# Tail of a pairwise-interaction kernel: column grouping of the final q accumulation, its hand-off from the tensor engine to the vector engine, and the closing column sum

A Trainium2 kernel in raw Bass, reviewed for correctness before it was run.

## The reference

~~~python
import numpy as np
import jax
import jax.numpy as jnp
def _softmax(x, axis=-1):
    return jax.nn.softmax(x, axis=axis)
def _gelu(x):
    return jax.nn.gelu(x, approximate=True)
def _silu(x):
    return jax.nn.silu(x)
def _sigmoid(x):
    return jax.nn.sigmoid(x)
def _layernorm(x, axis=-1, eps=1e-05):
    m = jnp.mean(x, axis=axis, keepdims=True)
    v = jnp.var(x, axis=axis, keepdims=True)
    return (x - m) / jnp.sqrt(v + eps)
def _scatter_add(tgt, idx, src, axis=0):
    return tgt.at[idx].add(src)
def _segment_sum(src, seg, n):
    return jax.ops.segment_sum(src, seg, n)
kernel_name = 'mk_rec_standalone_d1_rec_r8_704400'
def setup_inputs(seed: int=0):
    np.random.seed(seed)
    _w = jnp.asarray
    def _rec_inputs():
        import jax
        import jax.numpy as jnp
        _rk = jax.random.key(seed)
        r_inputs = -0.00103678 + 1.00048 * jax.random.normal(jax.random.fold_in(_rk, 1), (512, 40, 16), jnp.float32)
        return r_inputs
    r_inputs = _rec_inputs()
    def _L0_rec_setup():
        import jax, jax.numpy as jnp
        import numpy as np
        B, M, D = (256, 40, 16)
        UNITS = [100, 100, 100]
        W_SCALE = 0.05
        key = jax.random.key(seed)
        ks = jax.random.split(key, 6)
        inputs = jax.random.normal(ks[0], (B, M, D), dtype=jnp.float32)
        W0 = jax.random.normal(ks[1], (M, M, UNITS[0]), dtype=jnp.float32) * W_SCALE
        W1 = jax.random.normal(ks[2], (M, UNITS[0], UNITS[1]), dtype=jnp.float32) * W_SCALE
        W2 = jax.random.normal(ks[3], (M, UNITS[1], UNITS[2]), dtype=jnp.float32) * W_SCALE
        b0 = jnp.zeros((UNITS[0],), dtype=jnp.float32)
        b1 = jnp.zeros((UNITS[1],), dtype=jnp.float32)
        b2 = jnp.zeros((UNITS[2],), dtype=jnp.float32)
        lin_w = jax.random.normal(ks[4], (sum(UNITS), 1), dtype=jnp.float32) * W_SCALE
        lin_b = jnp.zeros((1,), dtype=jnp.float32)
        return {'inputs': inputs, 'W0': W0, 'W1': W1, 'W2': W2, 'b0': b0, 'b1': b1, 'b2': b2, 'lin_w': lin_w, 'lin_b': lin_b}
    _L0_rec_all = _L0_rec_setup()
    _L0_rec_in = {k: v for k, v in _L0_rec_all.items() if k in ('W0', 'W1', 'W2', 'b0', 'b1', 'b2', 'lin_w', 'lin_b')}
    del _L0_rec_all
    return {'r_inputs': r_inputs, 'L0_rec_W0': _L0_rec_in['W0'], 'L0_rec_W1': _L0_rec_in['W1'], 'L0_rec_W2': _L0_rec_in['W2'], 'L0_rec_b0': _L0_rec_in['b0'], 'L0_rec_b1': _L0_rec_in['b1'], 'L0_rec_b2': _L0_rec_in['b2'], 'L0_rec_lin_w': _L0_rec_in['lin_w'], 'L0_rec_lin_b': _L0_rec_in['lin_b']}
def reference(r_inputs, L0_rec_W0, L0_rec_W1, L0_rec_W2, L0_rec_b0, L0_rec_b1, L0_rec_b2, L0_rec_lin_w, L0_rec_lin_b):
    import jax
    import jax.numpy as jnp
    def _L0_rec_ref(inputs, W0, W1, W2, b0, b1, b2, lin_w, lin_b):
        import jax, jax.numpy as jnp
        import numpy as np
        B, M, D = (256, 40, 16)
        UNITS = [100, 100, 100]
        W_SCALE = 0.05
        Ws = [W0, W1, W2]
        bs = [b0, b1, b2]
        base = inputs
        curr = base
        logit = []
        for Wk, bk in zip(Ws, bs):
            z = jnp.einsum('bid,bjd->bdij', base, curr)
            curr = jnp.einsum('bdij,ijh->bhd', z, Wk) + bk[None, :, None]
            logit.append(curr)
        pooled = jnp.sum(jnp.concatenate(logit, axis=1), axis=-1)
        out = pooled @ lin_w + lin_b
        return out
    y = _L0_rec_ref(r_inputs, L0_rec_W0, L0_rec_W1, L0_rec_W2, L0_rec_b0, L0_rec_b1, L0_rec_b2, L0_rec_lin_w, L0_rec_lin_b)
    return y
_drawn_inputs = setup_inputs
def setup_inputs(seed=0):
    import zlib
    import numpy as np
    out = dict(_drawn_inputs(seed))
    spreads = {'L0_rec_b0': (0.0, 0.1), 'L0_rec_b1': (0.0, 0.292), 'L0_rec_b2': (0.0, 0.294)}
    factors = {}
    for name, (base, spread) in spreads.items():
        noise = np.random.default_rng([zlib.crc32(name.encode()), seed]).standard_normal(out[name].shape)
        drawn = base * np.exp(spread * noise) if base else spread * noise
        out[name] = jnp.asarray(drawn.astype(out[name].dtype))
    for name, factor in factors.items():
        out[name] = (out[name] * factor).astype(out[name].dtype)
    return out
~~~

## The kernel before

This version failed with a data race:

~~~text
PsumBankConflict: PSUM bank conflict (core 0): DVE READ(q_ps1) and the earlier PE WRITE(q_ps1) both use PSUM bank 7, partitions 0-31, and nothing orders them: the earlier instruction is PE instruction #732 and engine DVE is only synchronized with PE instructions through #729. Two engines may not access one 2048-byte PSUM bank within the same 32-partition quadrant at the same time, reads included and whether or not their bytes overlap (here partitions 0-100 on PE and 0-100 on DVE): the bank is one single-ported RAM per partition and the hardware does not arbitrate. On trn2 the NEFF runs to completion and NRT reports TRAINIUM_NC_ERROR_TYPE_PSUM_COLLISION (NRT_EXEC_COMPLETED_WITH_ERR, code 1004), a colliding read can return corrupted data and a colliding Activation or DVE write is mostly dropped; measured for every pairing of a PE write, an Activation read or write and a DVE read or write in one block, clean across quadrants and across banks. Order the two with a semaphore wait, or put them on different banks. (neuron-cc's scheduler fences such pairs, in a pass concourse does not run; Tile serializes the accesses to each PSUM bank.)
Prior Instruction I-1275 :  PE Matmult out=[dt.float32@q_ps1_set+768:[[1024, 101], [1, 256]]] in=[dt.float32r@z_low_set+14080:[[14336, 123], [1, 256]], dt.float32r@wq_high_set+606:[[707, 123], [1, 101]]] start_tensor_calc=False stop_tensor_calc=True tile_size=(128, 128) tile_position=(0, 0)  update:S[last_q_done]++1
[cut]
~~~

~~~python
from contextlib import ExitStack
import concourse.bass as bass
from concourse import mybir
B, M, D = 512, 40, 16
H = 100
F = M + 1
J = H + 1
T = 3
C = (F // 2 + 1) // T
K = T * F
U = D // 2
N = 2 * B
NCH = U * C
SLOTS = 2 * C
GATHER_AT = 3
LAG = 8
BODY = 2 * C
GI = 5
NG = M // GI + 1
DR = 64
DW = F + 2 + 3 * (C - 1)
SEL = (1, 2, 3, 5, 6, 8)
W1_CUTS = (0, 2, 4, 6, NG)
SMALL = DR + H + 3 + 128 + T * (C - 1)
LOW_AT = 64
XS = LOW_AT + F + 1
WARM, WARM_2 = 30, 4
WQ_AT = (9, 10)
GATHER = [(side, t, i0, n) for i0, n in ((0, 32), (32, F - 32)) for t in range(T) for side in range(2)]
POOL_GATHERS = 3
VP = 4
VK = M // VP
WC_CUTS = (0, 1, 3, C)
LAST_COLUMNS = (slice(0, B), slice(B, B + B // 2), slice(B + B // 2, N))
WQ_CUTS = (0, 2, C)
def build(nc, xa, xw, w0_pairs, w1x, w2h, small, out):
    fp32, f32r = mybir.dt.float32, mybir.dt.float32r
    ALU, ACT = mybir.AluOpType, mybir.ActivationFunctionType
    with ExitStack() as ctx:
        def sb(name, shape, dt=fp32):
            return ctx.enter_context(nc.sbuf_tensor(name, shape, dt))
        def sem(name):
            return ctx.enter_context(nc.semaphore(name))
        z_high = sb("z_high", [128, SLOTS, N], f32r)
        z_low = sb("z_low", [128, SLOTS, N], f32r)
        xb_z = sb("xb_z", [128, C, N])
        x_a = sb("x_a", [128, 2, N])
        wc_high = sb("wc_high", [128, C * J], f32r)
        wc_low = sb("wc_low", [128, C * J], f32r)
        wq_high = sb("wq_high", [128, C * J], f32r)
        wq_low = sb("wq_low", [128, C * J], f32r)
        pair_sb = sb("pair_sb", [128, 2, C * J])
        w2_d = sb("w2_d", [112, F * J])
        w1_post = sb("w1_post", [112, F * J])
        v_kh = sb("v_kh", [H, M])
        small_sb = sb("small_sb", [112, SMALL])
        select_r = sb("select_r", [XS, 128 + T * (C - 1)], f32r)
        const_sb = sb("const_sb", [1, 1])
        ones = sb("ones", [J, 1])
        warm_sb = sb("warm_sb", [128, B], mybir.dt.bfloat16)
        acc = sb("acc", [J, N])
        out_sb = sb("out_sb", [1, B])
        v_sb = small_sb[0:J, 0:DR]
        lw3_rows = small_sb[0:H, DR:DR + H]
        lw3, b2 = (small_sb[0:H, DR + H + i:DR + H + i + 1] for i in range(2))
        linb = small_sb[0:1, DR + H + 2:DR + H + 3]
        select_sb = small_sb[0:XS, DR + H + 3:]
        x_split = z_high[:, SLOTS - 1, :]
        c1_sb = [w1_post[0:J, i * N:(i + 1) * N] for i in range(2)]
        prod = w1_post[0:J, 2 * N:3 * N]
        c1_ps = [ctx.enter_context(nc.psum_tensor(f"c1_ps{i}", [128, N], fp32)) for i in range(2)]
        q_ps = [ctx.enter_context(nc.psum_tensor(f"q_ps{i}", [128, N], fp32)) for i in range(2)]
        sel_ps = dict(zip(SEL, (c1_ps[1], c1_ps[0], c1_ps[1], q_ps[0], q_ps[1], q_ps[0])))
        const_ps = q_ps[0][0:1, 0:1]
        warm_ps = q_ps[1][:, 0:B]
        d_ps = [t[:, h * B:(h + 1) * B] for t in (q_ps[1], q_ps[0]) for h in range(2)]
        out_ps = c1_ps[0][0:1, 0:B]
        d_dram = nc.dram_tensor("d_dram", [DR, DW * J], fp32, kind="Internal")
        xb_loaded = [sem(f"xb_loaded{c}") for c in range(C)]
        xa_loaded = [sem(f"xa_loaded{i}") for i in range(2)]
        w0_loaded = sem("w0_loaded")
        w1_loaded = [sem(f"w1_loaded{i}") for i in range(len(W1_CUTS) - 1)]
        w2_loaded = [sem(f"w2_loaded{i}") for i in range(VP)]
        small_loaded, selected = sem("small_loaded"), sem("selected")
        d_stored = sem("d_stored")
        dpair_loaded = [sem("dpair_loaded_sp"), sem("dpair_loaded_pool")]
        out_stored = sem("out_stored")
        w2_scaled, w2_scaled_pool = sem("w2_scaled"), sem("w2_scaled_pool")
        v_summed, v_copied = sem("v_summed"), sem("v_copied")
        const_done = sem("const_done")
        const_copied = sem("const_copied")
        dgroup_done, dgroup_copied = sem("dgroup_done"), sem("dgroup_copied")
        wc_sums, wc_highs, wc_ready = sem("wc_sums"), sem("wc_highs"), sem("wc_ready")
        wq_sums, wq_highs, wq_ready = sem("wq_sums"), sem("wq_highs"), sem("wq_ready")
        filled, equals_cleared = sem("filled"), sem("equals_cleared")
        z_done, high_done, low_done = sem("z_done"), sem("high_done"), sem("low_done")
        c1_done, c1_psum_free, c1_copied = sem("c1_done"), sem("c1_psum_free"), sem("c1_copied")
        z_slots_free, q_psum_free = sem("z_slots_free"), sem("q_psum_free")
        xa_high, xa_split = sem("xa_high"), sem("xa_split")
        acc_done = sem("acc_done")
        last_q_done = sem("last_q_done")
        last_done, total_done, out_ready = sem("last_done"), sem("total_done"), sem("out_ready")
        block = ctx.enter_context(nc.Block())
        def w2_piece(i):
            return w2_d[0:H, i * VK * H:(i + 1) * VK * H].rearrange("h (k g) -> h k g", g=H)
        lw3_piece = lw3_rows.unsqueeze(1).to_broadcast([H, VK, H])
        def d_rows(row, column, n, chunks, row_step, chunk_step):
            return bass.AP(tensor=d_dram, offset=(row * DW + column) * J,
                           ap=[[row_step * J, n], [chunk_step * J, chunks], [1, J]])
        def gather_d(eng, pieces, loaded):
            eng.wait_ge(equals_cleared, 1)
            eng.wait_ge(d_stored, 16 * 4)
            for side, t, i0, n in pieces:
                p, a, b = F * t + i0, i0 - t + 2, i0 + 2
                c0 = 1 if side == 1 and t == 0 else 0
                src = d_rows(a, b, n, C, DW + 1, T) if side == 0 else d_rows(b + T * c0, a, n, C - c0, DW + 1, T * DW)
                eng.dma_start(pair_sb[p:p + n, side, c0 * J:].rearrange("p (c j) -> p c j", j=J), src
                              ).then_inc(loaded, 16)
        @block.sync
        def _(sp):
            def load_xa(u, par):
                sp.dma_start(x_a[:, par, :], xa[:, bass.ds(u * N, N)]).then_inc(xa_loaded[par], 16)
            def load_xb(u, c):
                sp.dma_start(xb_z[:, c, :], xw[T * c:T * c + 128, bass.ds(u * N, N)]).then_inc(xb_loaded[c], 16)
            def load_w0():
                sp.dma_start(pair_sb[:, :, :], w0_pairs).then_inc(w0_loaded, 16)
            def load_w2(i):
                cols = slice(i * VK * H, (i + 1) * VK * H)
                sp.dma_start(w2_d[:, cols], w2h[:, cols]).then_inc(w2_loaded[i], 16)
            def load_w1(i):
                cols = slice(W1_CUTS[i] * GI * J, min(W1_CUTS[i + 1] * GI, F) * J)
                sp.dma_start(w1_post[:, cols], w1x[:, cols]).then_inc(w1_loaded[i], 16)
            sp.dma_start(small_sb[:, :], small).then_inc(small_loaded, 16)
            for i in range(VP):
                load_w2(i)
            load_xa(0, 0)
            load_xb(0, 0)
            for i in range(len(W1_CUTS) - 1):
                load_w1(i)
            load_w0()
            def store_d(column, i, n, rows=DR):
                sp.dma_start(d_dram[0:rows, column * J:(column + n) * J], w2_d[0:rows, i * J:(i + n) * J]
                             ).then_inc(d_stored, 16)
            load_xb(0, 4)
            sp.wait_ge(dgroup_copied, 4)
            store_d(2, 0, 4 * GI)
            store_d(F + 2, 0, T * (C - 1), 48)
            load_xa(1, 1)
            sp.wait_ge(dgroup_copied, NG)
            store_d(2 + 4 * GI, 4 * GI, F - 4 * GI)
            store_d(0, F - 2, 2)
            for c in range(C):
                if c == GATHER_AT:
                    gather_d(sp, GATHER[:-POOL_GATHERS], dpair_loaded[0])
                if C + c not in SEL:
                    sp.wait_ge(low_done, c + 1)
                    load_xb(1, c)
            with sp.Fori(0, U // 2 - 1) as it:
                for par in range(2):
                    u = it * 2 + (2 + par)
                    sp.wait_ge(z_done, (it * 2 + (1 + par)) * C)
                    load_xa(u, par)
                    for c in range(C):
                        sp.wait_ge(low_done, (it * 2 + (1 + par)) * C + (c + 1))
                        load_xb(u, c)
            sp.wait_ge(out_ready, 1)
            sp.dma_start(out, out_sb[:, :]).then_inc(out_stored, 16)
            sp.wait_ge(out_stored, 16)
        @block.vector
        def _(dve):
            def scale_w2(i):
                dve.wait_ge(w2_loaded[i], 16)
                nc.vector.tensor_tensor(w2_piece(i), w2_piece(i), lw3_piece, ALU.mult).then_inc(w2_scaled, 1)
            def sum_v(i, scaled, n):
                dve.wait_ge(scaled, n)
                nc.vector.tensor_reduce(out=v_kh[:, i * VK:(i + 1) * VK], in_=w2_piece(i), op=ALU.add,
                                        axis=mybir.AxisListType.X).then_inc(v_summed, 1)
            def form(it, m):
                u, c = divmod(m, C)
                dve.wait_ge(xa_loaded[u % 2], it * 16 + 16 * (u // 2 + 1))
                if m in SEL:
                    dve.wait_ge(selected, SEL.index(m) + 1)
                    x_b = sel_ps[m][0:K, :]
                else:
                    dve.wait_ge(xb_loaded[c], it * 32 + 16 * (u + 1 - sum(k % C == c for k in SEL)))
                    x_b = xb_z[0:K, c, :]
                nc.vector.tensor_tensor(xb_z[0:K, c, :], x_a[0:K, u % 2, :], x_b, ALU.mult).then_inc(z_done, 1)
            def split(it, m):
                c = m % C
                dve.wait_ge(high_done, it * BODY + (m + 1))
                dve.wait_ge(z_slots_free, it * BODY + (m + 1))
                nc.vector.tensor_tensor(z_low[0:K, m % SLOTS, :], xb_z[0:K, c, :],
                                        z_high[0:K, m % SLOTS, :].bitcast(fp32), ALU.subtract).then_inc(low_done, 1)
            def product(it, u):
                dve.wait_ge(z_slots_free, it * BODY + (SLOTS + C * (u + 1)))
                dve.wait_ge(c1_copied, it * 2 + (u + 1))
                dve.wait_ge(acc_done, it * 2 + (u + 1))
                nc.vector.tensor_tensor(prod, q_ps[u % 2][0:J, :], c1_sb[u % 2], ALU.mult).then_inc(q_psum_free, 1)
                dve.wait_ge(q_psum_free, it * 2 + (u + 3))
                nc.vector.tensor_tensor(acc[:, :], acc[:, :], prod, ALU.add).then_inc(acc_done, 1)
            def last_product(cols):
                nc.vector.tensor_tensor(prod[:, cols], q_ps[1][0:J, cols], c1_sb[1][:, cols],
                                        ALU.mult).then_inc(last_done, 1)
            def steps(it, m0):
                for m in range(m0, m0 + BODY):
                    form(it, m)
                    if m > 0:
                        if m >= 20 and (m - 20) % C == 0:
                            product(it, (m - 20) // C)
                        split(it, m - 1)
            dve.wait_ge(small_loaded, 16)
            scale_w2(0)
            sum_v(0, w2_scaled, 1)
            scale_w2(1)
            sum_v(1, w2_scaled, 2)
            scale_w2(3)
            sum_v(2, w2_scaled_pool, 1)
            sum_v(3, w2_scaled, 3)
            steps(0, 0)
            with dve.Fori(0, NCH // BODY - 1) as it:
                steps(it, BODY)
            split(0, NCH - 1)
            product(0, U - 2)
            dve.wait_ge(acc_done, U)
            nc.vector.tensor_tensor(acc[:, 0:B], acc[:, 0:B], acc[:, B:N], ALU.add).then_inc(acc_done, 1)
            dve.wait_ge(c1_copied, U)
            dve.wait_ge(acc_done, U)
            for i, cols in enumerate(LAST_COLUMNS):
                dve.wait_ge(last_q_done, i + 1)
                last_product(cols)
        @block.scalar
        def _(act):
            def round_high(it, m):
                act.wait_ge(z_done, it * BODY + (m + 1))
                act.wait_ge(z_slots_free, it * BODY + (m + 1))
                nc.scalar.activation(z_high[0:K, m % SLOTS, :], xb_z[0:K, m % C, :], ACT.Copy).then_inc(high_done, 1)
            def copy_c1(it, u):
                act.wait_ge(c1_done, it * 2 + (u + 1))
                if u >= 1:
                    act.wait_ge(q_psum_free, it * 2 + (u + 1))
                nc.scalar.activation(c1_sb[u % 2], c1_ps[u % 2][0:J, :], ACT.Copy).then_inc(c1_copied, 1)
                act.wait_ge(c1_copied, it * 2 + (u + 1))
                act.sem_inc(c1_psum_free, 1)
            def copy_v():
                act.wait_ge(v_summed, VP)
                nc.scalar.activation(v_sb[0:H, 0:1], v_kh[:, M - 1:M], ACT.Copy)
                nc.scalar.activation(v_sb[0:H, 2:2 + M], v_kh[:, :], ACT.Copy)
                nc.scalar.activation(v_sb[0:H, F + 2:DR], v_kh[:, 0:DR - F - 2], ACT.Copy).then_inc(v_copied, 1)
            def copy_d(g):
                n = (GI if g < NG - 1 else 1) * J
                act.wait_ge(dgroup_done, g + 1)
                nc.scalar.activation(w2_d[0:DR, g * GI * J:g * GI * J + n], d_ps[g % 4][0:DR, 0:n],
                                     ACT.Copy).then_inc(dgroup_copied, 1)
            def weights_high(i, cuts, sums, high, highs):
                cols = slice(cuts[i] * J, cuts[i + 1] * J)
                act.wait_ge(sums, i + 1)
                nc.scalar.activation(high[0:K, cols], pair_sb[0:K, 0, cols], ACT.Copy).then_inc(highs, 1)
            act.wait_ge(const_done, 1)
            nc.scalar.activation(const_sb[:, :], const_ps, ACT.Identity, bias=linb,
                                 scale=float(D)).then_inc(const_copied, 1)
            nc.scalar.activation(select_r[:, :], select_sb, ACT.Copy)
            act.wait_ge(xa_loaded[0], 16)
            nc.scalar.activation(x_split[0:XS], x_a[0:XS, 0, :], ACT.Copy).then_inc(xa_high, 1)
            copy_v()
            round_high(0, 0)
            copy_d(0)
            round_high(0, 1)
            for g in range(1, 4):
                copy_d(g)
            round_high(0, 2)
            copy_d(4)
            weights_high(0, WC_CUTS, wc_sums, wc_high, wc_highs)
            copy_d(5)
            round_high(0, 3)
            copy_d(6)
            copy_d(7)
            copy_d(8)
            weights_high(1, WC_CUTS, wc_sums, wc_high, wc_highs)
            round_high(0, 4)
            weights_high(2, WC_CUTS, wc_sums, wc_high, wc_highs)
            act.wait_ge(dgroup_copied, NG)
            for m in range(5, BODY):
                if m == SEL[-1]:
                    act.wait_ge(z_done, SEL[-1] + 1)
                    act.sem_inc(q_psum_free, 2)
                    act.sem_inc(c1_psum_free, 2)
                if m == 20 - LAG:
                    copy_c1(0, 0)
                for i in range(len(WQ_CUTS) - 1):
                    if WQ_AT[i] == m:
                        weights_high(i, WQ_CUTS, wq_sums, wq_high, wq_highs)
                round_high(0, m)
            with act.Fori(0, NCH // BODY - 1) as it:
                for m in range(BODY, 2 * BODY):
                    if (m - 20 + LAG) % C == 0:
                        copy_c1(it, (m - 20 + LAG) // C)
                    round_high(it, m)
            copy_c1(0, U - 1)
            act.wait_ge(total_done, 1)
            nc.scalar.activation(out_sb[:, :], out_ps, ACT.Identity, bias=const_sb[0:1, 0:1]).then_inc(out_ready, 1)
        @block.gpsimd
        def _(pool):
            nc.gpsimd.memset(ones[:, :], 1.0)
            nc.gpsimd.memset(warm_sb[:, :], 0.0).then_inc(filled, 1)
            nc.gpsimd.memset(acc[:, :], 0.0).then_inc(acc_done, 1)
            nc.gpsimd.sem_inc(z_slots_free, SLOTS)
            def weights(cuts, high, low, sums, highs, ready):
                for i in range(len(cuts) - 1):
                    cols = slice(cuts[i] * J, cuts[i + 1] * J)
                    nc.gpsimd.tensor_tensor(pair_sb[0:K, 0, cols], pair_sb[0:K, 0, cols], pair_sb[0:K, 1, cols],
                                            ALU.add).then_inc(sums, 1)
                    low_half(i, cuts, high, low, highs, ready)
            def low_half(i, cuts, high, low, highs, ready):
                cols = slice(cuts[i] * J, cuts[i + 1] * J)
                pool.wait_ge(highs, i + 1)
                nc.gpsimd.tensor_tensor(low[0:K, cols], pair_sb[0:K, 0, cols], high[0:K, cols].bitcast(fp32),
                                        ALU.subtract).then_inc(ready, 1)
            pool.wait_ge(small_loaded, 16)
            pool.wait_ge(w2_loaded[2], 16)
            nc.gpsimd.tensor_tensor(w2_piece(2), w2_piece(2), lw3_piece, ALU.mult).then_inc(w2_scaled_pool, 1)
            pool.wait_ge(w2_scaled_pool, 1)
            pool.wait_ge(xa_high, 1)
            nc.gpsimd.tensor_tensor(x_split[LOW_AT:XS], x_a[LOW_AT:XS, 0, :], x_split[LOW_AT:XS].bitcast(fp32),
                                    ALU.subtract).then_inc(xa_split, 1)
            pool.wait_ge(xa_split, 1)
            pool.wait_ge(w0_loaded, 16)
            weights(WC_CUTS, wc_high, wc_low, wc_sums, wc_highs, wc_ready)
            pool.wait_ge(wc_ready, len(WC_CUTS) - 1)
            nc.gpsimd.memset(pair_sb[0:F, 1, 0:J], 0.0).then_inc(equals_cleared, 1)
            gather_d(pool, GATHER[-POOL_GATHERS:], dpair_loaded[1])
            pool.wait_ge(dpair_loaded[0], 16 * (len(GATHER) - POOL_GATHERS))
            pool.wait_ge(dpair_loaded[1], 16 * POOL_GATHERS)
            weights(WQ_CUTS, wq_high, wq_low, wq_sums, wq_highs, wq_ready)
        @block.tensor
        def _(pe):
            def chunk_products(ps, high, low, m):
                c, slot = m % C, m % SLOTS
                for k, (w, z) in enumerate(((high, z_high), (low, z_high), (high, z_low))):
                    for h in range(2):
                        last = nc.tensor.matmul(ps[0:J, h * B:(h + 1) * B], w[0:K, c * J:(c + 1) * J],
                                                z[0:K, slot, h * B:(h + 1) * B],
                                                start=(c == 0 and k == 0), stop=(c == C - 1 and k == 2))
                return last
            def last_q(m, cols):
                c, slot = m % C, m % SLOTS
                for k, (w, z) in enumerate(((wq_high, z_high), (wq_low, z_high), (wq_high, z_low))):
                    last = nc.tensor.matmul(q_ps[1][0:J, cols], w[0:K, c * J:(c + 1) * J], z[0:K, slot, cols],
                                            start=False, stop=(c == C - 1 and k == 2 and cols.stop % B == 0))
                return last
            def c1_chunk(it, m):
                u, c = divmod(m, C)
                if m == 0:
                    pe.wait_ge(z_done, SEL[1] + 1)
                if m in WC_CUTS[:-1]:
                    pe.wait_ge(wc_ready, WC_CUTS.index(m) + 1)
                pe.wait_ge(high_done, it * BODY + (m + 1))
                pe.wait_ge(low_done, it * BODY + (m + 1))
                if c == 0 and u >= 1:
                    pe.wait_ge(c1_psum_free, it * 2 + (u + 1))
                last = chunk_products(c1_ps[u % 2], wc_high, wc_low, m)
                if c == C - 1:
                    last.then_inc(c1_done, 1)
            def q_chunk(it, m):
                u, c = divmod(m, C)
                if m in WQ_CUTS[:-1]:
                    pe.wait_ge(wq_ready, WQ_CUTS.index(m) + 1)
                if c == 0:
                    pe.wait_ge(q_psum_free, it * 2 + (u + 1))
                chunk_products(q_ps[u % 2], wq_high, wq_low, m).then_inc(z_slots_free, 1)
            def select_xb(m):
                u, c = divmod(m, C)
                if u == 0:
                    pe.wait_ge(xa_split, 1)
                else:
                    pe.wait_ge(xa_loaded[u], 16)
                for h in range(2):
                    cols = slice(h * B, (h + 1) * B)
                    w, x = (select_r, x_split[0:XS, cols]) if u == 0 else (select_sb[0:F], x_a[0:F, u, cols])
                    last = nc.tensor.matmul(sel_ps[m][:, cols], w[:, T * c:T * c + 128], x, start=True, stop=True)
                last.then_inc(selected, 1)
            def constant():
                nc.tensor.matmul(const_ps, lw3, b2, start=True, stop=True
                                 ).then_inc(const_done, 1)
            def d_group(g):
                n = (GI if g < NG - 1 else 1) * J
                if g == 0:
                    pe.wait_ge(v_copied, 1)
                    pe.wait_ge(const_copied, 1)
                if g in W1_CUTS:
                    pe.wait_ge(w1_loaded[W1_CUTS.index(g)], 16)
                if g >= 4:
                    pe.wait_ge(dgroup_copied, g - 3)
                nc.tensor.matmul(d_ps[g % 4][0:DR, 0:n], v_sb[:, :], w1_post[0:J, g * GI * J:g * GI * J + n],
                                 start=True, stop=True).then_inc(dgroup_done, 1)
            pe.wait_ge(small_loaded, 16)
            constant()
            pe.wait_ge(filled, 1)
            for _ in range(WARM):
                nc.tensor.matmul(warm_ps, warm_sb[:, 0:128], warm_sb[:, :], start=True, stop=True)
            for _ in range(WARM_2):
                nc.tensor.matmul(warm_ps, warm_sb[:, 0:128], warm_sb[:, :], start=True, stop=True)
            select_xb(1)
            for g in range(NG):
                d_group(g)
                if g == 1:
                    select_xb(2)
                if g == 3:
                    pe.wait_ge(z_done, 2)
                    select_xb(3)
            c1_chunk(0, 0)
            pe.wait_ge(dgroup_copied, NG)
            select_xb(5)
            select_xb(6)
            for m in range(1, LAG):
                if m == 4:
                    pe.wait_ge(z_done, 6)
                    select_xb(8)
                c1_chunk(0, m)
            whole = (NCH - LAG) // BODY
            with pe.Fori(0, whole) as it:
                for m in range(LAG, LAG + BODY):
                    q_chunk(it, m - LAG)
                    c1_chunk(it, m)
            for m in range(LAG + whole * BODY, NCH):
                q_chunk(0, m - LAG)
                c1_chunk(0, m)
            for m in range(NCH - LAG, NCH - 2):
                q_chunk(0, m)
            last_q(NCH - 2, LAST_COLUMNS[0])
            last_q(NCH - 1, LAST_COLUMNS[0]).then_inc(last_q_done, 1)
            pe.wait_ge(acc_done, U + 1)
            pe.wait_ge(c1_psum_free, U + 2)
            nc.tensor.matmul(out_ps, ones[:, :], acc[:, 0:B], start=True, stop=False)
            last_q(NCH - 2, slice(B, N))
            last_q(NCH - 1, LAST_COLUMNS[1]).then_inc(last_q_done, 1)
            last_q(NCH - 1, LAST_COLUMNS[2]).then_inc(last_q_done, 1)
            for i, cols in enumerate(LAST_COLUMNS):
                pe.wait_ge(last_done, i + 1)
                last = nc.tensor.matmul(out_ps[:, cols.start % B:(cols.stop - 1) % B + 1], ones[:, :], prod[:, cols],
                                        start=False, stop=(i == len(LAST_COLUMNS) - 1))
            last.then_inc(total_done, 1)
def kernel(r_inputs, L0_rec_W0, L0_rec_W1, L0_rec_W2, L0_rec_b0, L0_rec_b1, L0_rec_b2, L0_rec_lin_w, L0_rec_lin_b):
    import numpy as np
    import concourse.bacc as bacc
    from concourse.bass_utils import run_bass_kernel_spmd
    x, w0, w1, w2, b0, b1, b2, lw, lb = (np.asarray(a) for a in (
        r_inputs, L0_rec_W0, L0_rec_W1, L0_rec_W2, L0_rec_b0, L0_rec_b1, L0_rec_b2, L0_rec_lin_w, L0_rec_lin_b))
    f = x.dtype
    xt = np.ones((F, D * B), f)
    xt[:M] = x.transpose(1, 2, 0).reshape(M, D * B)
    p = np.arange(128)
    xa = np.ascontiguousarray(xt[(p % F - p // F) % F])
    xw = np.ascontiguousarray(xt[np.arange(128 + T * (C - 1)) % F])
    full = np.zeros((F, F, J), f)
    full[:M, :M, :H] = w0
    full[M, M, :H] = b0
    full[M, M, H] = 1
    rows = np.arange(K)
    a = (rows % F - rows // F) % F
    w0_pairs = np.zeros((128, 2, C, J), f)
    for c in range(C):
        b = (rows + T * c) % F
        w0_pairs[:K, 0, c] = full[a, b]
        w0_pairs[:K, 1, c] = full[b, a]
    w0_pairs[:F, 1, 0] = 0
    w1x = np.zeros((112, F, J), f)
    w1x[:H, :M, :H] = w1.transpose(2, 0, 1)
    w1x[:H, M, H] = b1
    w1x[H, M, :H] = lw[:H, 0]
    w2h = np.zeros((112, M, H), f)
    w2h[:H] = w2.transpose(1, 0, 2)
    small = np.zeros((112, SMALL), f)
    small[:H, [1, F + 1]] = lw[H:2 * H]
    small[H, [1, F + 1]] = 1
    small[:H, DR:DR + H] = lw[2 * H:, 0]
    small[:H, DR + H] = lw[2 * H:, 0]
    small[:H, DR + H + 1] = b2
    small[0, DR + H + 2] = lb[0]
    feature = (p % F - p // F) % F
    for first, n in ((0, F), (LOW_AT, 2 * F - LOW_AT), (2 * F + 1, XS - 2 * F - 1)):
        small[first:first + n, DR + H + 3:] = feature[first:first + n, None] == np.arange(128 + T * (C - 1)) % F
    arrays = {
        "xa": xa, "xw": xw, "w0_pairs": w0_pairs.reshape(128, 2, C * J), "w1x": w1x.reshape(112, F * J),
        "w2h": w2h.reshape(112, M * H), "small": small,
    }
    nc = bacc.Bacc("TRN2", target_bir_lowering=False, num_devices=1)
    args = {n: nc.dram_tensor(n, v.shape, mybir.dt.from_np(v.dtype), kind="ExternalInput").ap()
            for n, v in arrays.items()}
    out = nc.dram_tensor("out", (1, B), mybir.dt.float32, kind="ExternalOutput").ap()
    build(nc, out=out, **args)
    r = run_bass_kernel_spmd(nc, [arrays], core_ids=[0])
    return r.results[0]["out"].reshape(B, 1)
~~~

## The change

The kernel folds three interaction layers into two quadratic forms in x, c1 and q, and sums c1·q over features and depth pairs. At the tail, the tensor engine finishes q for columns 0:512, issues the matmul for the already accumulated part, and then finishes columns 512:1024 as one group with a single completion increment. The vector engine multiplies the first half while the second is computed. It then takes the second half in two 256-column pieces, so that the closing matmuls can overlap the multiplication.

~~~diff
--- before.py
+++ after.py
@@ -225,9 +225,9 @@
             nc.vector.tensor_tensor(acc[:, 0:B], acc[:, 0:B], acc[:, B:N], ALU.add).then_inc(acc_done, 1)
             dve.wait_ge(c1_copied, U)
             dve.wait_ge(acc_done, U)
             for i, cols in enumerate(LAST_COLUMNS):
-                dve.wait_ge(last_q_done, i + 1)
+                dve.wait_ge(last_q_done, min(i, 1) + 1)
                 last_product(cols)
         @block.scalar
         def _(act):
             def round_high(it, m):
@@ -344,9 +344,9 @@
             def last_q(m, cols):
                 c, slot = m % C, m % SLOTS
                 for k, (w, z) in enumerate(((wq_high, z_high), (wq_low, z_high), (wq_high, z_low))):
                     last = nc.tensor.matmul(q_ps[1][0:J, cols], w[0:K, c * J:(c + 1) * J], z[0:K, slot, cols],
-                                            start=False, stop=(c == C - 1 and k == 2 and cols.stop % B == 0))
+                                            start=False, stop=(c == C - 1 and k == 2))
                 return last
             def c1_chunk(it, m):
                 u, c = divmod(m, C)
                 if m == 0:
@@ -431,10 +431,9 @@
             pe.wait_ge(acc_done, U + 1)
             pe.wait_ge(c1_psum_free, U + 2)
             nc.tensor.matmul(out_ps, ones[:, :], acc[:, 0:B], start=True, stop=False)
             last_q(NCH - 2, slice(B, N))
-            last_q(NCH - 1, LAST_COLUMNS[1]).then_inc(last_q_done, 1)
-            last_q(NCH - 1, LAST_COLUMNS[2]).then_inc(last_q_done, 1)
+            last_q(NCH - 1, slice(B, N)).then_inc(last_q_done, 1)
             for i, cols in enumerate(LAST_COLUMNS):
                 pe.wait_ge(last_done, i + 1)
                 last = nc.tensor.matmul(out_ps[:, cols.start % B:(cols.stop - 1) % B + 1], ones[:, :], prod[:, cols],
                                         start=False, stop=(i == len(LAST_COLUMNS) - 1))
~~~

## The check

The check is the build for the chip, then a run in the instruction-level simulator with its race detector on. The run must end, and the outputs must be finite and agree with the reference within bounds. The ways it can end:

A. it passes
B. a data race: two accesses to the same memory (SBUF, PSUM or DRAM) that nothing orders, a PSUM bank conflict among them
C. a semaphore race: a wait that different increments can meet, or an increment or clear that is not ordered with a wait and can change what the wait sees
D. deadlock or hang: instructions wait on each other for ever, whether the build finds the cycle, the simulator stops, or the run times out
E. NaN or inf turns up in an output or on the way
F. wrong values: finite, but they differ from the reference by more than the check allows
G. a read of memory that was never written or still holds another tile's data, or an access out of bounds
H. the build refuses the kernel: no space, an operand or instruction that the hardware rules do not allow, or a check of the builder such as low-precision accumulation
I. the chip stops the program with an error

## The review, before the run

Constants: B=512, N=1024, C=7, U=8, NCH=56, LAG=8, BODY=SLOTS=14. Each `[128, N]` fp32 PSUM tensor takes two banks. The earlier report puts the upper half of `q_ps1` in bank 7, so `q_ps` covers banks 4–7 and `c1_ps` covers 0–3.

**`q_ps[1]`, the place that failed.** PE finishes columns 0:512 (bank 6) with `last_q(NCH - 1, LAST_COLUMNS[0]).then_inc(last_q_done, 1)`. It finishes 512:1024 (bank 7) with `last_q(NCH - 1, slice(B, N)).then_inc(last_q_done, 1)`. The increment sits on the last of three matmuls, and PE completes matmuls in order.

DVE waits for `min(i, 1) + 1`, which is 1, 2, 2. The read of bank 6 therefore overlaps only writes to banks 0 and 7. Both reads of bank 7 come after PE's final write to it. PE writes nothing more to `q_ps`. The reported pair is ordered, and no second pair takes its place.

**Count of `last_q_done`.** There are two increments, both from PE in program order, and the largest wait is 2. No wait for 3 remains.

**Accumulation.** Chunks 54 and 55 have c=5 and c=6, so `start=False` continues groups opened at m=49, one per bank. The `stop` flag is set once per bank, on chunk 55 with k=2. Dropping `cols.stop % B == 0` changes nothing, because the remaining stops are 512 and 1024. A 512-column fp32 output is exactly one bank, as in `chunk_products`.

**`out_ps` (bank 0).** It aliases `c1_ps[0]`. PE waits for `c1_psum_free` at U+2=10: 2 initial increments plus 8 copies, so ACT has finished its last read. `acc_done` at U+1=9 is the memset, seven products and the fold of the two halves.

The opening matmul writes all 512 columns with `start=True`. The closing three write 0:512, 0:256 and 256:512 with `start=False`. Interleaved q matmuls touch bank 7, so they cannot clear bank 0's written-bits. ACT reads after `total_done`, which is on the last matmul.

The final `stop=True` covers only 256:512. The Trainium skill page on PSUM says `last_mm` has no observable effect on hardware and that hardware allows a synchronised mid-group read, so on the chip this is harmless.

**`prod` and `c1_sb[1]`.** DVE overwrites `prod` after `acc_done` ≥ 8, so the add that read it is complete. `c1_copied` ≥ 8 covers the copy of u=7. PE reads a `prod` slice only after `last_done` reaches i+1. DVE's next slice is disjoint in SBUF.

**Deadlock.**
- DVE's `product(0, 6)` needs `z_slots_free` 63, which is 14 + chunks 0..48. PE issues all of these before its tail waits.
- PE's wait on `acc_done` 9 needs no `last_q_done`.
- ACT's `copy_c1(0, 7)` needs `c1_done` 8 and `q_psum_free` 8 (2 + products 0..5). Both are met earlier.
- DVE's wait for 2 is met by PE without `last_done`.

There is no cycle.

**Earlier phases are unchanged.** `select_xb(3)` waits for `z_done` 2, and `select_xb(8)` for 6. `c1_chunk(0,0)` waits for 3, which covers the DVE read of `sel_ps[2]` in `c1_ps[0]`. The d groups reuse banks after `dgroup_copied`, and selections 5 and 6 wait for all nine copies.

**Layout.** Low halves in rows 64–81 give features 22–39, and rows 83–105 give 40 and 0–21; each occurs once, and row 82 is zero. Distances t+3c cover 0..20 for F=41, so every unordered pair appears once. The diagonal's second side is zeroed for both weight sets. Gather rows reach 60 of 64 and columns 60 of 61. Rows 48 and above are never read beyond column 42.

**Numerics.** Three f32r products of high and low halves, fp32 accumulation, and constant 16·(lw3·b2)+linb: sound.

Least trust: the split `out_ps` accumulation, since the earlier run had not reached its end.

Chances: A 0.93, B 0.02, C 0.01, D 0.01, E 0.005, F 0.01, G 0.005, H 0.005, I 0.005.

Forecast: A.

## The result

The version passed the check.

## Why

**Bank 7, where the earlier try failed.** That run shows the pair exactly. The PE write was to `q_ps1_set+768`, 256 columns, with `update:S[last_q_done]++1`. That is the piece 768:1024. DVE was synchronised only through #729, three matmuls earlier, which is the last matmul of the piece 512:768.

DVE could thus read 512:768 while PE wrote 768:1024. The bytes were disjoint but lay in one 2048-byte bank, and the report says disjoint bytes do not help.

Now `last_q(NCH - 1, slice(B, N)).then_inc(last_q_done, 1)` puts one increment on the last of three matmuls, each 512 columns wide. DVE's `dve.wait_ge(last_q_done, min(i, 1) + 1)` waits for 1, 2, 2. Both reads of bank 7 follow PE's last write there. The read of columns 0:512 uses bank 6, while PE goes on in banks 0 and 7.

**Counts.** There are two increments of `last_q_done`, and the largest wait is 2. Had the wait stayed `i + 1`, DVE's third wait would need a third increment that no longer exists. PE's final wait for `last_done` 3 would then hang as well (not run). A wait of 1 for all pieces would bring back the bank 7 race (not run).

**Operands of the merged matmuls.** Chunks 54 and 55 sit in z slots 12 and 13. PE's own `c1_chunk(0, 55)` has already waited for `high_done` and `low_done` at 56. No later chunk reuses a slot.

**Accumulation of q.** Every `last_q` matmul has `start=False`, so it continues the group opened at chunk 49 in each bank. Giving the late group `start=True` would discard the earlier chunks' sum (not run).

**`out_ps`, bank 0.** The opening matmul over `acc[:, 0:B]` has `start=True` and covers all 512 columns. The three closing ones add with `start=False`. The q matmuls between them write bank 7 and cannot clear bank 0's bits.

PE enters only after `pe.wait_ge(c1_psum_free, U + 2)`, which is 2 initial increments plus 8 copies. ACT has then read `c1_ps` for the last time. `pe.wait_ge(acc_done, U + 1)` is 9: the memset, seven products and the fold.

**`prod`.** DVE overwrites it after `dve.wait_ge(acc_done, U)`, when the last add that read it is done. PE reads each piece only after `last_done` reaches `i + 1`. DVE's next piece has other columns in SBUF, where the bank rule does not apply.

**What the evidence does not settle.** One pass shows that the whole meets the check. The three edits were not tried apart, so whether dropping `cols.stop % B == 0` matters is not shown. Both remaining `last_q` column ranges end on a multiple of B, so by reading, the flag is the same. The error margin and the time lost by the later read are not shown.

## On a chip

The pass leaves open timing, and the accuracy of the high/low split with the chip's own f32r arithmetic; nothing shown measures either. The bank order rests on semaphores attached to the matmuls themselves, which the Trainium skill's page "PSUM — Partial Sum Buffer" gives as the right completion signal. The same page reports that a missed order of this kind can end with status 1004 and wrong data, when the two accesses meet in the bank at the same time, and no chip run is shown for this version.

## The review in hindsight

The review was right. The deciding step was setting the waits "1, 2, 2" against the two increments and then asking in banks, not bytes, what PE could still write: "The read of bank 6 therefore overlaps only writes to banks 0 and 7."

It also followed the consequences. It checked that no wait for 3 remained, that PE's wait on DVE's `acc_done` before the second increment needs no `last_q_done`, that PE gives that increment without `last_done`, and that `out_ps` keeps its partial sums while q matmuls run in between.

One small gap is real. It never said what makes the z operands of the merged matmuls valid. `last_q` has no waits of its own and relies on `c1_chunk` for chunks 54 and 55 earlier in PE's program. That closes safely, but it should have been a line. Its least-trusted place, the split `out_ps` sum, was a fair choice, since the earlier report came from the tail before any final output was seen.

## What to carry to other kernels

When a result in PSUM is handed over in pieces, cut the pieces at bank boundaries: a reader on another engine must not overlap any write to the same bank in the same 32-partition quadrant, even where the columns are disjoint, so check which writes to that bank are still to come when the reader's wait is met. When hand-overs are merged, recount increments against the largest wait, because a leftover higher wait becomes a hang. After the hand-over this kernel still uses finer pieces in SBUF, with one increment of `last_done` per piece; check that each consumer waits for the increment of the piece it reads.
